# A change to a kernel

A Trainium2 kernel in raw Bass. Each change is traced through the code before it is run; then its result is given, and at the end why.

## The inputs

From the reference program:

~~~python
kernel_name = 'mk_metaformer_d2_conv_nchw256_r4_e4d76e'
~~~

The reference program's inputs, by name, type and shape:

~~~text
x: float32 [8, 64, 24, 24]
L0_conv_w11: float32 [32, 64]
L0_conv_g1: float32 [32]
L0_conv_b1: float32 [32]
L0_conv_m1: float32 [32]
L0_conv_v1: float32 [32]
L0_conv_w12: float32 [64, 496]
L0_conv_g2: float32 [64]
L0_conv_b2: float32 [64]
L0_conv_m2: float32 [64]
L0_conv_v2: float32 [64]
L0_conv_wfc: float32 [64, 128]
L0_conv_bfc: float32 [64]
L0_ffn_Wr: float32 [64, 8]
L0_ffn_br: float32 [8]
L0_ffn_W1: float32 [8, 64, 128]
L0_ffn_b1: float32 [8, 128]
L0_ffn_W2: float32 [8, 128, 64]
L0_ffn_b2: float32 [8, 64]
L0_ffn_gamma: float32 [64]
L0_ffn_beta: float32 [64]
L1_conv_w: float32 [64, 64, 3, 3]
L1_ffn_Wg: float32 [64, 8]
L1_ffn_bg: float32 [8]
L1_ffn_W1: float32 [8, 64, 256]
L1_ffn_b1: float32 [8, 256]
L1_ffn_W2: float32 [8, 256, 64]
L1_ffn_b2: float32 [8, 64]
~~~

## The kernel

This version passes the check below. Parts that the changes do not touch are left out, as marked.

~~~python
from contextlib import ExitStack
import numpy as np
import concourse.bass as bass
from concourse import mybir
BATCH, CH, HT, WD = 8, 64, 24, 24
PIX = HT * WD
MID = 32
EXP = 8
F0 = 128
F1 = 256
HID = F1 // 128
PAIRS = BATCH // 2
COLS = PAIRS * PIX
BANK = 384
TILE = 128
NT = COLS // TILE
NCH = COLS // BANK
GROUPS = 2
GCH = NCH // GROUPS
GCOLS = COLS // GROUPS
GN = 2 * NT // GROUPS
PIECES = 4
PIECE = BANK // PIECES
STATS = 3
STAT = BANK // STATS
HALFPIX = PIX // 2
ROWS = HT // 2
GT = 4
TAPS = 9
PADW = WD + 2
PADN = (HT + 2) * PADW
CAPACITY = -(-BATCH * PIX * 5 // (4 * EXP))
UNITS = EXP * HID
TEAM = 2
TEAMS = EXP // TEAM
BLOCKS = F1 // 64
# ... lines 37 to 39 left out
ALU = mybir.AluOpType
ACT = mybir.ActivationFunctionType
AX = mybir.AxisListType.X
EARLY = {
# ... lines 44 to 51 left out
LATE = {
# ... lines 53 to 55 left out
def places(table):
    out, at = {}, 0
    for name, n in table.items():
        out[name] = (at, at + n)
        at += n
    return out, at
def chunk(c):
    return slice(c * BANK, (c + 1) * BANK)
def chunks_for(p):
    return -(-(p + 1) * PIX // BANK)
def chunks_under(q):
    return -(-(SPANS[q][0] + SPANS[q][1]) // BANK)
def images_for(c):
    return -(-(c + 1) * BANK // PIX)
def images_in(c):
    return c * BANK // PIX
def pieces(c):
    out, a = [], c * BANK
    while a < (c + 1) * BANK:
        p, y0 = a // PIX, a % PIX // WD
        ny = min(HT - y0, ((c + 1) * BANK - a) // WD)
        out.append((p, y0, ny))
        a += ny * WD
    return out
RT_SUM, RT_L1, RT_SOFT1, RT_PICKED, RT_L2, RT_IDX, RT_HOT, RT_DIFF, RT_B1, RT_WD, RT_WB, RT_WDT, RT_B2 = 1, 3, 5, 11, 12, 13, 14, 16, 17, 20, 21, 23, 24
B1_AT, WEIGHT_AT, B2_AT = 400, 416, 432
GT_LOGITS, GT_APART, GT_ALL = 1, 10, 19
GATE_PIECES = 4
GATE_PIECE = BANK // GATE_PIECES
GATES_OUT = 16 * 2 * GATE_PIECES
FAR = 3e38
SPANS = [(0, 512), (512, 512), (1024, 512), (1536, 512), (2048, 256)]
STEPS = len(SPANS) * TEAMS * BLOCKS
RING = 2
HELD = 4
BOTH_FROM = 7
GATE_LOADS = [[(0, 2), (2, 4), (4, 8)]] + [[(0, 8)]] * (len(SPANS) - 1)
LN_BANK = [[6, 7, 5, 0, 1, 6], [7, 6, 7, 6, 7, 5]]
BATCHES = [[[0], [1, 2], [3, 4, 5]], [[0, 1, 2], [3, 4], [5]]] + [[[0, 1, 2], [3, 4, 5]]] * 3
ROWS_AT = [0, 3, 6, 6, 6]
SUMS_BANK = [[6, 7, 0], [7, 6, 5]]
AMP_BANK = [2, 3]
Y_BANK = [4, 0]
FC_BANK = [5, 1]
SLOTS = 8
TURNED_BANK = [5, 7]
GROUP_BANK = [0, 6]
CONV_PAIR = [1, 2, 3, 3]
LOGIT_BANK = [4, 6]
def batch_of(i, c):
    return next(b for b, cs in enumerate(BATCHES[i]) if c in cs)
ROOTED = [(0, 0), (0, 1), (0, 2), (1, 0), (1, 1), (1, 2), (2, 1), (3, 0), (3, 1), (4, 0)]
def rooted_by(i, b):
    return len([k for k in range(b + 1) if (i, k) in ROOTED])
def sums_bank(i, b):
    return SUMS_BANK[i][b] if i < 2 else ln_bank(i, BATCHES[i][b][1])
def same_bank(i, c):
    return max([k for k in range(c) if ln_bank(i, k) == ln_bank(i, c)], default=None)
def ln_bank(i, c):
    if (i, c) == (3, 2):
        return GROUP_BANK[1]
    return LN_BANK[i][c] if i < 2 else GROUP_BANK[c // GCH] + (c % GCH + i) % 2
def second_mixture():
    at = [(q, g, b) for q in range(len(SPANS)) for g in range(TEAMS) for b in range(BLOCKS)]
    out = [("hidden", *at[n]) for n in range(2)]
    for n in range(0, STEPS, 2):
        out += [("hidden", *at[k]) for k in range(n + 2, min(n + 4, STEPS))] + [("down", *at[k]) for k in (n, n + 1)]
    return out
ORDER = {
    "PE": """
# ... lines 126 to 132 left out
        hidden0 0, weights, hidden0 2, bias, down0 0 0, hidden0 4, down0 0 1, hidden0 6, down0 1 0, hidden0 8, down0 1 1, hidden0 10, root 2 0, down0 2 0, hidden0 12, down0 2 1, spread 2 0, spread 2 1, hidden0 14, spread 2 2,
        center 3 0, center 3 1, center 3 2, down0 3 0, down0 3 1, root 3 0, unread 3, root 2 1, spread 3 0, spread 3 1, spread 3 2, conv 0,
        spread 2 3, spread 2 4, conv 1, center 4 0, spread 2 5, center 3 3, center 4 1, center 4 2, center 3 4, root 4 0, center 3 5, unread 3, root 3 1,
        spread 4 0, spread 4 1, warm 2 1, spread 4 2, mix 1, logits 0 0, logits 0 1, mix 1, logits 0 2, mix 7, spread 3 3, spread 3 4,
        spread 3 5, mix 1, conv 2, mix 2, conv 3, mix 4, center 4 3, center 4 4, mix 2, center 4 5, mix 4, root 4 1, mix 6, spread 4 3, spread 4 4,
        mix 4, spread 4 5, mix 2, logits 1 0, logits 1 1, logits 1 2, mix 126,
    """,
    "ACT": """
        constants, moments 0 0, root 0 0, moments 0 1, moments 0 2, moments 0 3, root 0 1, amplify 0, moments 0 4, moments 0 5, root 0 2, amplify 1, amplify 2,
        l1 0, l1 1, products 0 3, amplify 3, products 1 3, fc 0, fc 1, amplify 4, l1 2, l1 3, products 2 3, amplify 5, products 3 3, fc 2, fc 3, moments 1 0,
        moments 1 1, moments 1 2, l1 4, l1 5, root 1 0, products 4 3, products 5 3, fc 4, fc 5, moments 1 3, moments 1 4, moments 1 5, root 1 1, root 1 2,
        router, hidden0 0, hidden0 1, hidden0 2, hidden0 3, hidden0 4, hidden0 5, hidden0 6, hidden0 7,
        hidden0 8, hidden0 9, moments 2 0, moments 2 1, moments 2 2, hidden0 10, hidden0 11, hidden0 12, hidden0 13, hidden0 14, hidden0 15, table 0,
        moments 3 0, square 3 1, square 3 2, copy 3 1, copy 3 2, moments 2 3, root 3 0, moments 2 4, moments 2 5, root 2 1, moments 4 0, square 3 3,
        moments 4 1, square 4 2, copy 4 2, copy 3 3, root 4 0, moments 3 4, moments 3 5, root 3 1, table 1, mix 3, gate 0 2, mix 7, moments 4 3, moments 4 4,
        moments 4 5, mix 10, gate 1 2, mix 60,
    """,
    "DVE": """
        constants, root 0 0, spread 0 0, root 0 1, spread 0 1, spread 0 2, l1 0, root 0 2, shifted 0, shifted 1, shifted 2, shifted 3, spread 0 3, spread 0 4,
        l1 1, shifted 4, shifted 5, spread 0 5, shifted 6, shifted 7, l1_split 0, shifted 8, shifted 9, l1_split 1, spread_l1 0, l1 2, shifted 10, shifted 11, shifted 12, shifted 13,
        shifted 14, shifted 15, shifted 16, shifted 17, shifted 18, shifted 19, shifted 20, l1 3, shifted 21, shifted 22, shifted 23, spread_l1 1, shifted 24,
        shifted 25, fc 0, l1_split 2, fc 1, l1_split 3, l1 4, shifted 26, shifted 27, shifted 28, shifted 29, shifted 30, shifted 31, shifted 32, spread_l1 2, spread_l1 3, shifted 33,
        shifted 34, shifted 35, shifted 36, shifted 37, fc 2, shifted 38, shifted 39, shifted 40, l1 5, shifted 41, shifted 42, shifted 43, shifted 44, l1_split 4,
        shifted 45, shifted 46, l1_split 5, shifted 47, root 1 0, fc 3, spread_l1 4, spread 1 0, spread_l1 5, spread 1 1, spread 1 2, fc 4, fc 5, center_w2, root 1 1, root 1 2,
        spread 1 3, spread 1 4, spread 1 5, router, select 0 1, select 1 0, down0 0 1, select 1 1, select 2 0, down0 1 1, select 2 1, select 3 0, root 2 0, spread 2 0, spread 2 1, spread 2 2, down0 2 1, select 3 1, down0 3 1, root 3 0, spread 3 0, spread 3 1, spread 3 2, root 2 1, conv 0, spread 2 3,
        spread 2 4, conv 1, spread 2 5, root 4 0, spread 4 0, spread 4 1, spread 4 2, root 3 1, gate 0 0, gate 0 1, gate 0 2, gate 0 3, turn_all 0,
        spread 3 3, spread 3 4, spread 3 5, conv 2, mix 1, conv 3, mix 1, root 4 1, mix 1, spread 4 3, spread 4 4, spread 4 5, mix 1, gate 1 0, gate 1 1,
        gate 1 2, gate 1 3, mix 1, turn_all 1, mix 15,
    """,
}
def order(engine):
    mix = iter([step for step in second_mixture()
                if engine == "PE" or (engine == "ACT" and step[0] == "hidden")
                or (engine == "DVE" and step[0] == "down" and step[3] == BLOCKS - 1)])
    out = []
    for entry in ORDER[engine].split(","):
        name, *at = entry.split() or [""]
        at = [int(a) for a in at]
# ... lines 171 to 175 left out
def build(nc, x, early_in, mix0_in, late_in, gates_hbm, out):
# ... lines 177 to 180 left out
    with ctx:
        def sb(name, shape, dt=F32):
            return ctx.enter_context(nc.sbuf_tensor(name, shape, dt))
        def sem(name):
            return ctx.enter_context(nc.semaphore(name))
# ... lines 186 to 188 left out
        def E(name, rows=128):
            return early[0:rows, at_e[name][0]:at_e[name][1]]
        def M(name, rows=128):
            return mix0[0:rows, at_m[name][0]:at_m[name][1]]
        def L(name, rows=128):
            return late[0:rows, at_l[name][0]:at_l[name][1]]
        X = sb("X", [128, COLS])
        D = sb("D", [128, COLS])
        Q = sb("Q", [128, COLS])
        N = sb("N", [128, COLS])
# ... lines 199 to 218 left out
        yraw = sb("yraw", [128, COLS])
        w1sel = sb("w1sel", [128, PAIRS, 2, F0])
        h0 = amp_flat[:, 0:COLS].rearrange("p (s n) -> p s n", s=4)
        tmp = [D[:, 0:512], D[:, 512:1024]]
        w2sum = sb("w2sum", [128, EXP + 1])
        imsum = sb("imsum", [128, 2, PAIRS])
        msum = sb("msum", [128, 2, BATCH])
        r8 = sb("r8", [8, 16, 8])
        pick = sb("pick", [8, 2, 8])
        pickv = sb("pickv", [8, 4])
        pickd = sb("pickd", [8, 2, BATCH, 2])
        pickb = sb("pickb", [128, BATCH * 2])
        picki = sb("picki", [1, BATCH * 2], I32)
        hot = sb("hot", [8, 2, BATCH * 2])
        b1sel = sb("b1sel", [128, BATCH * 2])
        best8 = sb("best8", [8, EXP])
        expert8 = sb("expert8", [8, EXP], mybir.dt.uint32)
        wdT = sb("wdT", [8, 8])
        b2sel = sb("b2sel", [128, PAIRS])
        w2sel = sb("w2sel", [128, BATCH, 2, CH])
        img = sb("img", [128, PAIRS, PADN])
        gB_odd = sb("gB_odd", [128, EXP * 512])
        lg, key, gcmp, gw, pick1 = (yraw[:, q * GN * EXP:(q + 1) * GN * EXP].rearrange("p (n e) -> p n e", e=EXP)
                                    for q in range(5))
        gmx = sb("gmx", [128, 3, GN])
        apart = sb("apart", [128, 4, GN])
        gw_wide = sb("gw_wide", [128, 2 * GCH * GATE_PIECE])
        gT = sb("gT", [128, 2 * GCH * GATE_PIECE])
        gB = [moved[:, :, :, :].rearrange("p s a n -> p (s a n)")[:, 0:EXP * 512].rearrange("p (e n) -> p e n", e=EXP),
              gB_odd[:, :].rearrange("p (e n) -> p e n", e=EXP)]
        h2 = [h1, h0]
        PS = ctx.enter_context(nc.psum_tensor("PS", [128, 8, 512], F32))
        def pair(k, n=BANK, lo=0, hi=128):
            return PS[lo:hi, 2 * k:2 * k + 2, 0:n]
        def psum(bank):
            return PS[:, bank, 0:BANK]
        def cols(t, c):
            return t[:, chunk(c)]
        def icols(t, p, lo=0, hi=128):
            return t[lo:hi, p * PIX:(p + 1) * PIX].rearrange("p (j n) -> p j n", j=2)
        def two(t):
            return t.rearrange("p (j n) -> p j n", j=2)
        x_in = [sem(f"x_in{i}") for i in range(PAIRS)]
        first_ld, rows_ld, early_ld, mix0_ld, late_ld = sem("first_ld"), sem("rows_ld"), sem("early_ld"), sem("mix0_ld"), sem("late_ld")
        filled, still, second_x = sem("filled"), sem("still"), sem("second_x")
# ... lines 264 to 266 left out
        root = sem("root")
        rows_zero, sel_zero, sel_done = sem("rows_zero"), sem("sel_zero"), sem("sel_done")
        LN = [{k: sem(f"ln{i}_{k}") for k in
               ("centered", "squared", "copied", "summed", "rooted", "inverted", "spread", "normed")}
              for i in range(5)]
        amp_mm, amp_done = sem("amp_mm"), sem("amp_done")
        moved_in = [sem(f"moved_in{i}") for i in range(SLOTS)]
        moved_sw = [sem(f"moved_sw{i}") for i in range(SLOTS)]
        l1_mm, l1_max, l1_inv, l1_sq, l1_bc = sem("l1_mm"), sem("l1_max"), sem("l1_inv"), sem("l1_sq"), sem("l1_bc")
        l1_high, l1_rows, half_done = sem("l1_high"), sem("l1_rows"), sem("half_done")
        turned_mm, gram_done, y_mm, y_copied = sem("turned_mm"), sem("gram_done"), sem("y_mm"), sem("y_copied")
        y_scaled, y_act, fc_mm, x1_done = sem("y_scaled"), sem("y_act"), sem("fc_mm"), sem("x1_done")
        rt, rt_pe, rt_act = sem("rt"), sem("rt_pe"), sem("rt_act")
        w2_less = sem("w2_less")
        first_w1, sel_w1, sel_w2 = sem("first_w1"), sem("sel_w1"), sem("sel_w2")
        f0_mm, f0_act, f0_out, f0_res = sem("f0_mm"), sem("f0_act"), sem("f0_out"), sem("f0_res")
        x2_done = sem("x2_done")
        img0 = sem("img0")
        conv_mm, x3_done = sem("conv_mm"), sem("x3_done")
        lg_mm, gt, gt_act = sem("lg_mm"), sem("gt"), sem("gt_act")
        wide_zero, gT_done = sem("wide_zero"), sem("gT_done")
        gates_out = [sem(f"gates_out{g}") for g in range(GROUPS)]
        gB_in = [[sem(f"gB_in{q}_{k}") for k in range(len(GATE_LOADS[q]))] for q in range(len(SPANS))]
        f1_mm, f1_act = sem("f1_mm"), sem("f1_act")
        f1_out, o_mul, o_add = sem("f1_out"), sem("o_mul"), sem("o_add")
        stored = sem("stored")
        def down_bank(m):
            return 6 if m >= BOTH_FROM and m % 2 else 4
        def ring(n):
            return (n + 1) % RING
        def hid(n, half):
            return h2[n // 2 % 2][:, 2 * (n % 2) + half, :]
        def hidden0_pair(n):
            return (0, 1, 3)[n % 3] if n < 10 else (1, 3)[n % 2]
        ov = out.rearrange("(h p) c y z -> h c p (y z)", h=2)
        xv = x.rearrange("(h p) c y z -> p h c (y z)", h=2)
        def landed_by(n):
            return 32 * ((n // GT + 1) // 2)
        def shift_group(queue, landed, c, t, parts):
            n = GT * c + t
            queue.wait_ge(amp_done, 2 * c + 2)
            if n >= SLOTS:
                queue.wait_ge(gram_done, 2 * (n - SLOTS) + 2)
            for s in parts:
                d = shift_of(t, s)
                rows = MID // 2 if d == MID // 2 else MID
                queue.dma_start(moved[MID * s:MID * s + rows, n % SLOTS, :, :], amp[64 * (s // 2) + d:64 * (s // 2) + d + rows, c, :, :]).then_inc(landed[n % SLOTS], 16)
        def chosen(engine, p, k, half):
            n = 2 * (2 * p + k) + half
            return engine.value_load(picki[0:1, n:n + 1], min_val=0, max_val=EXP - 1)
        def pick_w1(engine, p, k, half):
            rows = slice(64 * half, 64 * half + 64)
            e = chosen(engine, p, k, half)
            return engine.tensor_copy(w1sel[rows, p, k, :], M("w1").rearrange("p (e f) -> p e f", e=EXP)[rows, bass.ds(e, 1), :])
        block = ctx.enter_context(nc.Block())
        @block.sync
        def _(sp):
            sp.dma_start(X[0:64, 0:PIX], xv[0, 0]).then_inc(x_in[0], 16)
            sp.dma_start(early[:, 0:at_e["stat_rows"][0]], early_in[:, 0:at_e["stat_rows"][0]]).then_inc(first_ld, 16)
            sp.dma_start(early[:, at_e["stat_rows"][0]:at_e["l1_sum"][0]], early_in[:, at_e["stat_rows"][0]:at_e["l1_sum"][0]]).then_inc(rows_ld, 16)
            for p in range(2, PAIRS):
                sp.dma_start(X[0:64, p * PIX:(p + 1) * PIX], xv[p, 0]).then_inc(x_in[p], 16)
            sp.dma_start(early[:, at_e["l1_sum"][0]:], early_in[:, at_e["l1_sum"][0]:]).then_inc(early_ld, 16)
            sp.dma_start(mix0[:, :], mix0_in).then_inc(mix0_ld, 16)
            for c in range(NCH):
                for t in range(GT if c else 0):
                    shift_group(sp, moved_in, c, t, (0, 1))
            sp.wait_ge(moved_sw[(GT * NCH - 1) % SLOTS], landed_by(GT * NCH - 1))
            sp.dma_start(late[:, :], late_in).then_inc(late_ld, 16)
            def gates_to_hbm(g):
                sp.wait_ge(gT_done, g + 1)
                for half in range(2):
                    dst = gates_hbm[EXP * half:EXP * half + EXP, GCOLS * g:GCOLS * (g + 1)].rearrange("e (c k n) -> k e c n", k=GATE_PIECES, n=GATE_PIECE)
                    for k in range(GATE_PIECES):
                        src = gT[32 * k:32 * k + EXP, GCH * GATE_PIECE * half:GCH * GATE_PIECE * (half + 1)].rearrange("e (c n) -> e c n", n=GATE_PIECE)
                        sp.dma_start(dst[k], src).then_inc(gates_out[g], 16)
                sp.wait_ge(gates_out[g], GATES_OUT)
            def gates_over_channels(q):
                a, n = SPANS[q]
                for k, (e0, e1) in enumerate(GATE_LOADS[q]):
                    for half in range(2):
                        src = gates_hbm[EXP * half + e0:EXP * half + e1, a:a + n].unsqueeze(0).to_broadcast([64, e1 - e0, n])
                        sp.dma_start(gB[q % 2][64 * half:64 * half + 64, e0:e1, 0:n], src).then_inc(gB_in[q][k], 16)
            def store(q):
                a, n = SPANS[q]
                sp.wait_ge(o_add, EXP * (q + 1))
                count = 0
                for p in range(a // PIX, -(-(a + n) // PIX)):
                    lo, hi = max(a, p * PIX), min(a + n, (p + 1) * PIX)
                    for half in range(2):
                        if half == 0 or q < len(SPANS) - 1:
                            sp.dma_start(ov[half][:, p, lo - p * PIX:hi - p * PIX], X[64 * half:64 * half + 64, lo:hi]).then_inc(stored, 16)
                        count += 1
                return count
            gates_to_hbm(0)
            sp.wait_ge(f0_mm, 4 * PAIRS)
            gates_over_channels(0)
            gates_over_channels(1)
            gates_to_hbm(1)
            sent = 0
            for q in range(len(SPANS)):
                if q + 2 < len(SPANS):
                    sp.wait_ge(o_mul, EXP * (q + 1))
                    gates_over_channels(q + 2)
                sent += store(q)
            sp.wait_ge(stored, 16 * sent)
        @block.tensor
        def _(pe):
            spare = [(4, filled, 1)]
            def center(i, c):
                if i == 0:
                    pe.wait_ge(first_ld, 16)
                    for p in range(images_for(c)):
                        pe.wait_ge(x_in[p], 16 if p == 1 else 32)
                    if images_for(c) > 1:
                        pe.wait_ge(second_x, 16)
# ... lines 383 to 394 left out
                else:
# ... lines 396 to 398 left out
                    if i == 4:
                        pe.wait_ge(x3_done, images_for(c))
                        if g == 1:
                            pe.wait_ge(x3_done, PAIRS)
                    if k < 2 and i > 2:
                        pe.wait_ge(LN[i - 1]["normed"], GCH * g + k + 2)
                    if (i, c) == (3, 2):
                        pe.wait_ge(f0_act, 4 * PAIRS)
                    elif k == 2:
                        pe.wait_ge(LN[i]["squared"], c - 1)
                        pe.wait_ge(LN[i]["copied"], c - 1)
                pe.matmul(psum(ln_bank(i, c)), E("center"), X[:, chunk(c)], start=True, stop=True).then_inc(LN[i]["centered"], 1)
            def unread(n):
                bank, read, count = spare[-1]
                pe.wait_ge(filled, 1)
                pe.wait_ge(read, count)
                for _ in range(n):
                    pe.matmul(PS[:, bank, BANK:BANK + 128], fill[:, :], fill[:, :], start=len(spare) == 1, stop=True, skip_group_check=True)
            def warm(n, conv_read=0):
                pe.wait_ge(filled, 1)
                pe.wait_ge(first_ld, 16)
                pe.wait_ge(amp_done, 2 * NCH)
                if conv_read:
                    pe.wait_ge(x3_done, 1)
                for _ in range(n):
                    pe.matmul(PS[:, AMP_BANK[1], 0:256], fill[:, :], early[:, 0:256], start=True, stop=True, skip_group_check=True)
            def root_(i, b):
# ... lines 426 to 428 left out
                if i == 2:
                    pe.wait_ge(f0_act, (10, 4 * PAIRS)[b])
                for c in cs:
                    if i != 2 and ln_bank(i, c) == bank:
# ... lines 433 to 439 left out
                mm.then_inc(LN[i]["summed"], 1)
            def spread(i, c):
                b = batch_of(i, c)
                cs = BATCHES[i][b]
# ... lines 444 to 454 left out
                for k in range(STATS):
                    mm = pe.matmul(PS[:, ln_bank(i, c), k * STAT:(k + 1) * STAT], stat_sel[:, cs.index(c), k],
                                   rows[:, ROWS_AT[i] + b, :], start=True, stop=True, skip_group_check=True)
                mm.then_inc(LN[i]["spread"], 1)
            def amplify(c):
                pe.wait_ge(rows_ld, 16)
                pe.wait_ge(LN[0]["normed"], c + 1)
                if c > 0:
                    pe.wait_ge(amp_done, 2 * c)
                    pe.wait_ge(l1_max, c)
                for half in range(2):
                    q = slice(64 * half, 64 * half + 64)
                    pe.matmul(psum(AMP_BANK[half]), E("w11")[q], N[q, chunk(c)], start=True, stop=True).then_inc(amp_mm, 1)
            def l1(c):
                pe.wait_ge(early_ld, 16)
                pe.wait_ge(amp_done, 2 * c + 2)
                w = E("l1_sum").rearrange("p (k m) -> p k m", k=PIECES)
                for half in range(2):
                    for k in range(PIECES):
                        mm = pe.matmul(PS[32 * k:32 * k + 32, AMP_BANK[0], BANK:BANK + PIECE], w[:, half], amp[:, c, half, k * PIECE:(k + 1) * PIECE],
                                       start=half == 0, stop=half == 1, skip_group_check=True)
                mm.then_inc(l1_mm, 1)
                if c == NCH - 1:
                    spare.append((AMP_BANK[0], l1_max, NCH))
            def turned(t):
                pe.wait_ge(early_ld, 16)
                pe.wait_ge(amp_done, 2)
                pe.wait_ge(LN[0]["normed"], 3)
                w = E("turned").rearrange("p (t m) -> p t m", t=GT)[:, t]
                for half in range(2):
                    if t:
                        pe.wait_ge(gram_done, 2 * (t - 1) + half + 1)
                    pe.matmul(psum(TURNED_BANK[half]), w, amp[:, 0, half, :], start=True, stop=True).then_inc(turned_mm, 1)
# ... lines 488 to 513 left out
            def fc(c):
                pe.wait_ge(y_act, c + 1)
                pe.matmul(psum(FC_BANK[c % 2]), E("wfcx"), N[:, chunk(c)], start=True, stop=False)
                pe.matmul(psum(FC_BANK[c % 2]), E("wfcy"), yraw[:, chunk(c)], start=False, stop=True).then_inc(fc_mm, 1)
            def route_logits():
                pe.wait_ge(mix0_ld, 16)
                pe.wait_ge(rt, RT_SUM)
                for a in range(2):
                    mm = pe.matmul(PS[0:8, 4, 0:8], msum[:, a, :], M("wr"), start=a == 0, stop=a == 1)
                mm.then_inc(rt_pe, 1)
            def route_loads():
                pe.wait_ge(rt, RT_SOFT1)
                pe.matmul(PS[0:8, 4, 8:16], M("ones8", 8)[:, 0:8], r8[:, 4, :], start=True, stop=True).then_inc(rt_pe, 1)
            def route_picks():
                pe.wait_ge(rt, RT_PICKED)
                pe.matmul(PS[:, 4, 16:32], M("ones8", 8), pickd[:, 0, :, :].rearrange("p b c -> p (b c)"),
                          start=True, stop=True).then_inc(rt_pe, 1)
            def first_bias():
                pe.wait_ge(rt, RT_HOT)
                pe.matmul(PS[:, 5, B1_AT:B1_AT + 2 * BATCH], M("b1", 8), hot[:, 0, :], start=True, stop=True, skip_group_check=True).then_inc(rt_pe, 1)
            def weights():
                pe.wait_ge(rt, RT_WD)
                pe.matmul(PS[:, 5, WEIGHT_AT:WEIGHT_AT + 2 * BATCH], M("ones8", 8), pickd[:, 1, :, :].rearrange("p b c -> p (b c)"),
                          start=True, stop=True, skip_group_check=True).then_inc(rt_pe, 1)
            def bias():
                pe.wait_ge(rt, RT_WDT)
                pe.wait_ge(w2_less, 4)
                for half in range(2):
                    mm = pe.matmul(PS[64 * half:64 * half + 64, 5, B2_AT:B2_AT + PAIRS], M("b2", 8), wdT[:, PAIRS * half:PAIRS * half + PAIRS],
                                   start=True, stop=True, skip_group_check=True)
                mm.then_inc(rt_pe, 1)
            def hidden0(n):
                p, k = n // 4, n // 2 % 2
                if n % 2:
                    return
                pe.wait_ge(first_w1, 1)
                pe.wait_ge(sel_w1, 2 * (2 * p + k) + 1)
                pe.wait_ge(LN[1]["normed"], chunks_for(p))
                same = [m for m in range(n) for half in range(2) if hidden0_pair(m) == hidden0_pair(n + half)]
# ... lines 553 to 556 left out
                for j in range(2):
                    a = p * PIX + j * HALFPIX
                    for half in range(2):
                        q = slice(64 * half, 64 * half + 64)
                        mm = pe.matmul(PS[:, 2 * hidden0_pair(n + half) + j, 0:HALFPIX], w1sel[q, p, k, :], N[q, a:a + HALFPIX],
                                       start=True, stop=True)
                        if j == 1:
                            mm.then_inc(f0_mm, 1)
                if n == 0:
                    spare.append((4, rt, RT_IDX))
            def down0(p, k):
                pe.wait_ge(f0_act, 4 * p + 2 * k + 2)
                pe.wait_ge(sel_w2, 2 * (2 * p + k) + 2)
                if k == 0:
                    if p == 0:
                        pe.wait_ge(rt, RT_HOT)
                    else:
                        pe.wait_ge(f0_res, p)
                for j in range(2):
                    if (p, k, j) == (0, 0, 1):
                        pe.wait_ge(rt, RT_B2)
                    for half in range(2):
                        mm = pe.matmul(PS[64 * half:64 * half + 64, 4 + j, 0:HALFPIX], w2sel[:, PAIRS * half + p, k, :],
                                       h0[:, 2 * k + half, j * HALFPIX:(j + 1) * HALFPIX], start=k == 0, stop=k == 1,
                                       skip_group_check=True)
                mm.then_inc(f0_out, 1)
                if k == 1:
                    spare.append((4, f0_res, p + 1))
            def conv(p):
                pe.wait_ge(late_ld, 16)
                pe.wait_ge(LN[3]["normed"], chunks_for(p))
                if p == 0:
                    pe.wait_ge(f0_act, 4 * PAIRS)
                elif p == 1:
                    pe.wait_ge(f0_res, PAIRS)
                elif p == 2:
                    pe.wait_ge(LN[3]["normed"], NCH)
# ... lines 594 to 609 left out
            def logits(g, k):
                pe.wait_ge(late_ld, 16)
                pe.wait_ge(x3_done, PAIRS // GROUPS * (g + 1))
                pe.wait_ge(LN[4]["normed"], GCH * (g + 1) if g else k + 1)
                for half in range(2):
                    at = slice(64 * half, 64 * half + 64)
                    for n in range(GATE_PIECES):
                        a = (GCH * g + k) * BANK + n * GATE_PIECE
                        mm = pe.matmul(PS[32 * n:32 * n + 32, LOGIT_BANK[g] + half, k * GATE_PIECE:(k + 1) * GATE_PIECE], L("wg")[at],
                                       N[at, a:a + GATE_PIECE], start=True, stop=True, skip_group_check=True)
                if k == GCH - 1:
                    mm.then_inc(lg_mm, 1)
            def hidden(q, g, b):
# ... lines 623 to 626 left out
                if n < RING:
                    pe.wait_ge(x3_done, PAIRS // GROUPS)
                    if n == 1:
                        pe.wait_ge(LN[4]["normed"], GCH)
# ... lines 631 to 639 left out
            def down(q, g, b):
# ... lines 641 to 644 left out
                if b == 0:
# ... lines 646 to 648 left out
                    elif m == 0:
                        pe.wait_ge(x3_done, PAIRS // GROUPS)
                        pe.wait_ge(gt, GT_LOGITS)
                    else:
# ... lines 653 to 669 left out
        def _(act):
            def load_table(function):
                act.activation(unread[:, :], eps[:, 0:1], function)
            def constants():
                for p in range(PAIRS):
                    act.dma_start(X[64:128, p * PIX:(p + 1) * PIX], xv[p, 1]).then_inc(x_in[p], 16)
                act.wait_ge(epsset, 1)
                load_table(ACT.Sqrt)
                act.wait_ge(first_ld, 16)
                act.activation(bnw[:, 0:1], E("bn1")[:, 3:4], ACT.Sqrt, bias=eps[:, 1:2]).then_inc(bn_a, 1)
                act.activation(bnw[:, 4:5], E("bn2")[:, 3:4], ACT.Sqrt, bias=eps[:, 1:2]).then_inc(bn_a, 1)
            def moments(i, c):
                if i == 2:
                    act.wait_ge(f0_res, images_for(c))
                    act.activation(cols(Q, c), cols(D, c), ACT.Square).then_inc(LN[2]["squared"], 1)
                    return
                square(i, c)
                copy(i, c)
            def square(i, c):
                act.wait_ge(LN[i]["centered"], c + 1)
                act.activation(cols(Q, c), psum(ln_bank(i, c)), ACT.Square).then_inc(LN[i]["squared"], 1)
            def copy(i, c):
                act.wait_ge(LN[i]["centered"], c + 1)
                act.activation(cols(D, c), psum(ln_bank(i, c)), ACT.Copy).then_inc(LN[i]["copied"], 1)
            def root_(i, b):
                n = 32 * len(BATCHES[i][b])
                e = 0 if i in (0, 3) else 1
                act.wait_ge(LN[i]["summed"], b + 1)
                act.activation(roots[0:n, ROWS_AT[i] + b, :], PS[0:n, sums_bank(i, b), BANK:BANK + STAT], ACT.Sqrt,
                               bias=eps[0:n, e:e + 1]).then_inc(LN[i]["rooted"], 1)
                if (i, b) == (1, 2):
                    load_table(ACT.Exp)
            def table(function):
                load_table((ACT.Sqrt, ACT.Gelu)[function])
            def amplify(c):
                act.wait_ge(fold, 2)
                for half in range(2):
                    act.wait_ge(amp_mm, 2 * c + half + 1)
                    act.activation(amp[:, c, half, :], psum(AMP_BANK[half]), ACT.Relu, bias=bnw[:, 3:4],
                                   scale=bnw[:, 2:3]).then_inc(amp_done, 1)
            def l1(c):
                act.wait_ge(l1_inv, c + 1)
                act.activation(rl1sq[:, c % 2, :], rl1sq[:, c % 2, :], ACT.Square).then_inc(l1_sq, 1)
                act.wait_ge(l1_sq, c + 1)
                if c > 0:
                    act.wait_ge(l1_rows, c)
                act.activation(rl1high[:, :], rl1sq[:, c % 2, :], ACT.Copy, scale=E("stat_low")).then_inc(l1_high, 1)
            def products(c, t):
                if t == GT - 1:
                    act.wait_ge(y_mm, GT * (c + 1))
                    act.activation(cols(yraw, c), psum(Y_BANK[c % 2]), ACT.Copy).then_inc(y_copied, 1)
            def fc(c):
                act.wait_ge(y_scaled, c + 1)
                act.activation(cols(yraw, c), cols(yraw, c), ACT.Relu, bias=bnw[:, 7:8], scale=bnw[:, 6:7]).then_inc(y_act, 1)
            def router():
                act.wait_ge(rt, RT_L1)
                act.activation(r8[:, 3, :], r8[:, 0, :], ACT.Exp, bias=r8[:, 1, 0:1], accum_out=r8[:, 2, 0:1]).then_inc(rt_act, 1)
                act.wait_ge(rt, RT_L2)
                act.activation(r8[:, 7, :], r8[:, 6, :], ACT.Exp, accum_out=r8[:, 2, 1:2]).then_inc(rt_act, 1)
                load_table(ACT.Gelu)
                act.wait_ge(rt, RT_DIFF)
                act.activation(r8[:, 12, 1:2], r8[:, 12, 0:1], ACT.Tanh, scale=0.5).then_inc(rt_act, 1)
            def hidden0(n):
                p, k, half = n // 4, n // 2 % 2, n % 2
                act.wait_ge(f0_mm, n + 1)
                act.wait_ge(rt, RT_B1)
                if n >= 4:
                    act.wait_ge(f0_out, 2 * (p - 1) + k + 1)
                n_of = 2 * (PAIRS * half + p) + k
                act.activation(two(h0[:, 2 * k + half, :]), pair(hidden0_pair(n), HALFPIX), ACT.Gelu,
                               bias=b1sel[:, n_of:n_of + 1]).then_inc(f0_act, 1)
            def gate(g, k):
                if k == 2:
                    act.wait_ge(gt, GT_ALL * g + GT_APART)
                    act.activation(apart[:, 1, :], apart[:, 0, :], ACT.Tanh, scale=0.5).then_inc(gt_act, 1)
            def hidden(q, g, b):
                n = (TEAMS * q + g) * BLOCKS + b
                w = SPANS[q][1]
                act.wait_ge(late_ld, 16)
                if n < HELD:
                    act.wait_ge(f0_out, 2 * PAIRS)
                else:
                    act.wait_ge(f1_out, n - HELD + 1)
                act.wait_ge(f1_mm, n + 1)
                act.activation(h2[n // 2 % 2][:, 2 * (n % 2):2 * (n % 2) + 2, 0:w], pair(ring(n), w), ACT.Gelu,
                               bias=L("b1")[:, BLOCKS * g + b:BLOCKS * g + b + 1]).then_inc(f1_act, 1)
# ... lines 756 to 763 left out
            act.wait_ge(o_add, EXP * len(SPANS))
            act.dma_start(ov[1][:, PAIRS - 1, a - (PAIRS - 1) * PIX:], X[64:128, a:a + n]).then_inc(stored, 16)
        @block.gpsimd
        def _(pool):
            pool.dma_start(X[0:64, PIX:2 * PIX], xv[1, 0]).then_inc(second_x, 16)
            pool.memset(stat_sel[:, :, :, :].bitcast(F32), 0.0).then_inc(sel_zero, 1)
            pool.memset(img[:, :, :].rearrange("p b n -> p (b n)"), 0.0).then_inc(img0, 1)
            pool.wait_ge(sel_zero, 1)
            pool.wait_ge(img0, 1)
            pool.wait_ge(rows_ld, 16)
            for j in range(GCH):
                one = slice(32 * j, 32 * j + 32)
                pool.tensor_copy(stat_sel[one, j], E("stat_rows")[one].rearrange("p (k m) -> p k m", k=STATS)).then_inc(sel_done, 1)
            pool.wait_ge(sel_done, GCH)
            pool.wait_ge(early_ld, 16)
            pool.tensor_copy(half_sel[:, :, :], E("half_rows").rearrange("p (k m) -> p k m", k=PIECES)).then_inc(half_done, 1)
            for c in range(1, NCH):
                for t in range(GT):
                    behind = GT * c + t - 2
                    if behind >= GT:
                        pool.wait_ge(moved_in[behind % SLOTS], landed_by(behind))
                    if (c, t) == (1, GT - 1):
                        pool.wait_ge(still, 1)
                    shift_group(pool, moved_sw, c, t, (2, 3))
            pool.wait_ge(img0, 1)
            pool.memset(gw_wide[:, :], 0.0).then_inc(wide_zero, 1)
            pool.wait_ge(wide_zero, 1)
            pool.wait_ge(mix0_ld, 16)
            pool.wait_ge(rt, RT_IDX)
            for n in range(1, 4 * PAIRS):
                pick_w1(pool, n // 4, n // 2 % 2, n % 2).then_inc(sel_w1, 1)
        @block.vector
        def _(ve):
            ve.memset(eps[:, 0:1], 1e-6)
            ve.memset(eps[:, 1:2], 1e-5).then_inc(epsset, 1)
            ve.memset(fill[:, :], 0.0).then_inc(filled, 1)
            ve.memset(rows[:, :, :].bitcast(F32), 0.0).then_inc(rows_zero, 1)
            ve.wait_ge(rows_zero, 1)
            last = moved[MID * 3:MID * 4, :, :, :].rearrange("p (r t) h n -> p t r (h n)", t=GT)
            ve.memset(last[:, GT - 1], 0.0).then_inc(still, 1)
            step = {}
            def then(ins, s=rt):
                ins.then_inc(s, 1)
                step[s.name] = step.get(s.name, 0) + 1
                ve.wait_ge(s, step[s.name])
# ... lines 809 to 843 left out
            def high_and_low(i, b, n, y):
                then(ve.tensor_scalar(high[0:n], y, E("stat_low")[0:n], None, ALU.mult), root)
                ve.tensor_tensor(rows[0:n, ROWS_AT[i] + b, :], y, high[0:n].bitcast(F32), ALU.subtract).then_inc(LN[i]["inverted"], 1)
            def spread(i, c):
                ve.wait_ge(LN[i]["spread"], c + 1)
                if i == 2:
                    ve.wait_ge(f0_res, images_for(c))
# ... lines 851 to 875 left out
            def l1(c):
                ve.wait_ge(l1_mm, c + 1)
                if c > 0:
                    ve.wait_ge(l1_inv, c)
                if c > 1:
                    ve.wait_ge(l1_bc, c - 1)
                ve.tensor_scalar(rl1[:, :], PS[0:32 * PIECES, AMP_BANK[0], BANK:BANK + PIECE], 1e-12, None, ALU.max).then_inc(l1_max, 1)
                ve.wait_ge(l1_max, c + 1)
                q = rl1sq[:, c % 2, :]
                ve.reciprocal(q, rl1[:, :]).then_inc(l1_inv, 1)
            def l1_split(c):
                ve.wait_ge(l1_high, c + 1)
                if c > 1:
                    ve.wait_ge(l1_bc, c - 1)
                ve.tensor_tensor(rl1rows[:, c % 2, :], rl1sq[:, c % 2, :], rl1high[:, :].bitcast(F32), ALU.subtract).then_inc(l1_rows, 1)
# ... lines 891 to 905 left out
            def spread_l1(c):
                ve.wait_ge(y_copied, c + 1)
                ve.wait_ge(l1_bc, c + 1)
                ve.tensor_tensor(cols(yraw, c), psum(FC_BANK[c % 2]), cols(yraw, c), ALU.mult).then_inc(y_scaled, 1)
            def fc(c):
                ve.wait_ge(fc_mm, c + 1)
                ve.scalar_tensor_tensor(out=cols(X, c), in0=psum(FC_BANK[c % 2]), scalar=E("bfc"), in1=cols(X, c),
                                        op0=ALU.add, op1=ALU.add).then_inc(x1_done, 1)
            def center_w2():
                ve.wait_ge(mix0_ld, 16)
                w2 = M("w2").rearrange("p (e n) -> p e n", e=EXP)
                ve.tensor_reduce(w2sum[:, 0:EXP], w2, AX, ALU.add).then_inc(w2_less, 1)
                ve.tensor_reduce(w2sum[0:8, EXP:EXP + 1], M("b2", 8), AX, ALU.add).then_inc(w2_less, 1)
                ve.wait_ge(w2_less, 2)
                ve.scalar_tensor_tensor(out=w2, in0=w2sum[:, 0:EXP].unsqueeze(2).to_broadcast([128, EXP, CH]), scalar=-1.0 / CH,
                                        in1=w2, op0=ALU.mult, op1=ALU.add).then_inc(w2_less, 1)
                ve.scalar_tensor_tensor(out=M("b2", 8), in0=w2sum[0:8, EXP:EXP + 1].to_broadcast([8, CH]), scalar=-1.0 / CH,
                                        in1=M("b2", 8), op0=ALU.mult, op1=ALU.add).then_inc(w2_less, 1)
            def router():
                ve.wait_ge(mix0_ld, 16)
# ... lines 926 to 956 left out
                then(ve.tensor_scalar(hot[:, 0, :], PS[0:8, 4, 16:32], M("mine", 8), None, ALU.is_equal))
                assert step[rt.name] == RT_HOT
                pick_w1(ve, 0, 0, 0).then_inc(first_w1, 1)
                ve.wait_ge(rt_act, 2)
                then(ve.reciprocal(r8[:, 1, 2:3], r8[:, 2, 1:2]))
                then(ve.tensor_scalar(r8[:, 12, 0:1], r8[:, 7, 1:2], r8[:, 7, 0:1], r8[:, 1, 2:3], ALU.subtract, ALU.mult))
                assert step[rt.name] == RT_DIFF
                ve.wait_ge(rt_pe, 4)
                then(ve.tensor_copy(b1sel[:, :], PS[:, 5, B1_AT:B1_AT + 2 * BATCH]))
                assert step[rt.name] == RT_B1
                experts = [chosen(ve, 0, 0, half) for half in range(2)]
                ve.wait_ge(rt_act, 3)
                for k in range(2):
                    then(ve.tensor_scalar(pickv[:, 2 + k:3 + k], r8[:, 12, 1:2], (-0.5, 0.5)[k], 0.5, ALU.mult, ALU.add))
                then(ve.tensor_tensor(pickd[:, 1, :, :], diag, weight.unsqueeze(1).to_broadcast(wide), ALU.mult))
                assert step[rt.name] == RT_WD
                ve.wait_ge(rt_pe, 5)
                then(ve.tensor_copy(pickb[:, :], PS[:, 5, WEIGHT_AT:WEIGHT_AT + 2 * BATCH]))
                assert step[rt.name] == RT_WB
                then(ve.tensor_tensor(hot[:, 1, :], hot[:, 0, :], pickb[0:8, :], ALU.mult))
                then(ve.tensor_reduce(wdT[:, :], hot[:, 1, :].rearrange("p (b k) -> p b k", k=2), AX, ALU.add))
                assert step[rt.name] == RT_WDT
                for half in range(2):
                    pick_w2(0, 0, half, experts[half])
                ve.wait_ge(rt_pe, 6)
                then(ve.tensor_copy(b2sel[:, :], PS[:, 5, B2_AT:B2_AT + PAIRS]))
                assert step[rt.name] == RT_B2
            def pick_w2(p, k, half, e):
                b = PAIRS * half + p
                w2 = M("w2").rearrange("p (e n) -> p e n", e=EXP)
                ve.tensor_scalar(w2sel[:, b, k, :], w2[:, bass.ds(e, 1), :], pickb[:, 2 * b + k:2 * b + k + 1], None, ALU.mult).then_inc(sel_w2, 1)
            def select(p, k):
                for half in range(2):
                    pick_w2(p, k, half, chosen(ve, p, k, half))
            def down0(p, k):
                if k == 1:
                    ve.wait_ge(f0_out, 2 * p + 2)
                    ve.scalar_tensor_tensor(out=icols(D, p), in0=pair(2, HALFPIX), scalar=b2sel[:, p:p + 1],
                                            in1=icols(N, p), op0=ALU.add, op1=ALU.add).then_inc(f0_res, 1)
            def conv(p):
                ve.wait_ge(conv_mm, p + 1)
                for j in range(2):
                    a = p * PIX + j * HALFPIX
                    for lo, hi in ([(0, 128)], [(0, 64), (64, 128)])[j]:
                        o = 64 * j - lo if j else 0
                        last = ve.scalar_tensor_tensor(out=X[lo:hi, a:a + HALFPIX], in0=PS[o:o + hi - lo, 2 * CONV_PAIR[p] + j, 0:HALFPIX],
                                                       scalar=1.0 / TAPS, in1=X[lo:hi, a:a + HALFPIX], op0=ALU.mult, op1=ALU.add)
                last.then_inc(x3_done, 1)
# ... lines 1005 to 1046 left out
            def turn_all(g):
                ve.transpose(gT[:, :], gw_wide[:, :]).then_inc(gT_done, 1)
                ve.wait_ge(gT_done, g + 1)
# ... lines 1050 to 1075 left out
def halves(a):
    return np.concatenate([a, a], axis=0)
def column(v):
    return np.reshape(v, (-1, 1))
def blockdiag(a):
    out = np.zeros((128, 128), np.float32)
    out[0:64, 0:64] = a
    out[64:128, 64:128] = a
    return out
def pack(table, parts):
    at, n = places(table)
    out = np.zeros((128, n), np.float32)
    for name, (a, b) in at.items():
        part = np.asarray(parts[name])
        part = part.reshape(part.shape[0], -1)
        out[0:part.shape[0], a:b] = part
    return out
def shift_of(t, s):
    return GT * t + s + 1
def gram_weights(w12):
    first, second = np.triu_indices(MID, k=1)
    number = np.zeros((MID, MID), np.int64)
    number[first, second] = np.arange(len(first))
    out = np.zeros((128, GT, CH), np.float32)
    for t in range(GT):
        for s in range(4):
            d = shift_of(t, s)
            for i in range(MID if d < MID // 2 else MID // 2):
                j = (i + d) % MID
                out[MID * s + i, t] = w12[:, number[min(i, j), max(i, j)]]
    return out
# ... lines 1107 to 1110 left out
        for half in range(2):
# ... lines 1112 to 1117 left out
        for half in range(2):
# ... lines 1119 to 1170 left out
def kernel(**inputs):
    import concourse.bacc as bacc
    from concourse.bass_utils import run_bass_kernel_spmd
    v = {name: np.asarray(a) for name, a in inputs.items()}
    early, mix0, late = packed(v)
    arrays = {"x_in": np.ascontiguousarray(v["x"]), "early_in": early, "mix0_in": mix0, "late_in": late}
    nc = bacc.Bacc("TRN2", target_bir_lowering=False, num_devices=1)
    aps = [nc.dram_tensor(name, a.shape, F32, kind="ExternalInput").ap() for name, a in arrays.items()]
    out = nc.dram_tensor("out", (BATCH, CH, HT, WD), F32, kind="ExternalOutput").ap()
    gates_hbm = nc.dram_tensor("gates_hbm", (2 * EXP, COLS), F32, kind="Internal").ap()
    build(nc, *aps, gates_hbm, out)
    return run_bass_kernel_spmd(nc, [arrays], core_ids=[0]).results[0]["out"]
~~~

## The check

Each version is built for the chip and then run in the instruction-level simulator with its race detector on. The run must end, and the outputs must be finite and agree with the reference within bounds. A version can fail by a data race, a semaphore race, a deadlock, NaN or inf, wrong values, a read of memory that it has not written, or a refusal by the build. The simulator fills memory that was never written with NaN and refuses most reads of bytes that still belong to an earlier tile.

## Change 1, to the kernel above

~~~diff
--- before.py
+++ after.py
@@ -154,7 +154,7 @@
         shifted 25, fc 0, l1_split 2, fc 1, l1_split 3, l1 4, shifted 26, shifted 27, shifted 28, shifted 29, shifted 30, shifted 31, shifted 32, spread_l1 2, spread_l1 3, shifted 33,
         shifted 34, shifted 35, shifted 36, shifted 37, fc 2, shifted 38, shifted 39, shifted 40, l1 5, shifted 41, shifted 42, shifted 43, shifted 44, l1_split 4,
         shifted 45, shifted 46, l1_split 5, shifted 47, root 1 0, fc 3, spread_l1 4, spread 1 0, spread_l1 5, spread 1 1, spread 1 2, fc 4, fc 5, center_w2, root 1 1, root 1 2,
-        spread 1 3, spread 1 4, spread 1 5, router, select 0 1, select 1 0, down0 0 1, select 1 1, select 2 0, down0 1 1, select 2 1, select 3 0, root 2 0, spread 2 0, spread 2 1, spread 2 2, down0 2 1, select 3 1, down0 3 1, root 3 0, spread 3 0, spread 3 1, spread 3 2, root 2 1, conv 0, spread 2 3,
+        spread 1 3, spread 1 4, spread 1 5, router, select 0 1, select 1 0, down0 0 1, select 1 1, select 2 0, down0 1 1, select 2 1, root 2 0, spread 2 0, spread 2 1, spread 2 2, down0 2 1, down0 3 1, root 3 0, spread 3 0, spread 3 1, spread 3 2, root 2 1, conv 0, spread 2 3,
         spread 2 4, conv 1, spread 2 5, root 4 0, spread 4 0, spread 4 1, spread 4 2, root 3 1, gate 0 0, gate 0 1, gate 0 2, gate 0 3, turn_all 0,
         spread 3 3, spread 3 4, spread 3 5, conv 2, mix 1, conv 3, mix 1, root 4 1, mix 1, spread 4 3, spread 4 4, spread 4 5, mix 1, gate 1 0, gate 1 1,
         gate 1 2, gate 1 3, mix 1, turn_all 1, mix 15,
@@ -236,6 +236,7 @@
         wdT = sb("wdT", [8, 8])
         b2sel = sb("b2sel", [128, PAIRS])
         w2sel = sb("w2sel", [128, BATCH, 2, CH])
+        w2last = sb("w2last", [128, 4, CH])
         img = sb("img", [128, PAIRS, PADN])
         gB_odd = sb("gB_odd", [128, EXP * 512])
         lg, key, gcmp, gw, pick1 = (yraw[:, q * GN * EXP:(q + 1) * GN * EXP].rearrange("p (n e) -> p n e", e=EXP)
@@ -278,7 +279,7 @@
         y_scaled, y_act, fc_mm, x1_done = sem("y_scaled"), sem("y_act"), sem("fc_mm"), sem("x1_done")
         rt, rt_pe, rt_act = sem("rt"), sem("rt_pe"), sem("rt_act")
         w2_less = sem("w2_less")
-        first_w1, sel_w1, sel_w2 = sem("first_w1"), sem("sel_w1"), sem("sel_w2")
+        first_w1, sel_w1, sel_w2, sel_w2p, copied_w2 = sem("first_w1"), sem("sel_w1"), sem("sel_w2"), sem("sel_w2p"), sem("copied_w2")
         f0_mm, f0_act, f0_out, f0_res = sem("f0_mm"), sem("f0_act"), sem("f0_out"), sem("f0_res")
         x2_done = sem("x2_done")
         img0 = sem("img0")
@@ -566,7 +567,10 @@
                     spare.append((4, rt, RT_IDX))
             def down0(p, k):
                 pe.wait_ge(f0_act, 4 * p + 2 * k + 2)
-                pe.wait_ge(sel_w2, 2 * (2 * p + k) + 2)
+                if p < PAIRS - 1:
+                    pe.wait_ge(sel_w2, 2 * (2 * p + k) + 2)
+                else:
+                    pe.wait_ge(sel_w2p, 2 * k + 2)
                 if k == 0:
                     if p == 0:
                         pe.wait_ge(rt, RT_HOT)
@@ -792,6 +796,18 @@
             pool.wait_ge(rt, RT_IDX)
             for n in range(1, 4 * PAIRS):
                 pick_w1(pool, n // 4, n // 2 % 2, n % 2).then_inc(sel_w1, 1)
+            pool.wait_ge(sel_w1, 4 * PAIRS - 1)
+            pool.wait_ge(w2_less, 4)
+            pool.wait_ge(rt, RT_WB)
+            w2 = M("w2").rearrange("p (e n) -> p e n", e=EXP)
+            p = PAIRS - 1
+            for k in range(2):
+                for half in range(2):
+                    b = PAIRS * half + p
+                    e = chosen(pool, p, k, half)
+                    pool.tensor_copy(w2last[:, 2 * k + half, :], w2[:, bass.ds(e, 1), :]).then_inc(copied_w2, 1)
+                    pool.wait_ge(copied_w2, 2 * k + half + 1)
+                    pool.tensor_scalar(w2sel[:, b, k, :], w2last[:, 2 * k + half, :], pickb[:, 2 * b + k:2 * b + k + 1], None, ALU.mult).then_inc(sel_w2p, 1)
         @block.vector
         def _(ve):
             ve.memset(eps[:, 0:1], 1e-6)
~~~

### Trace

1. Hunks in order.
 - DVE order: `select 3 0` and `select 3 1` removed. Touches `w2sel` for p = 3 and `sel_w2`.
 - Buffer `w2last` [128, 4, CH] added, 4*64*4 = 1024 bytes per partition.
 - Semaphores `sel_w2p` and `copied_w2` added.
 - PE `down0`: p < 3 waits on `sel_w2`, p = 3 waits on `sel_w2p` for 2*k+2.
 - Pool tail: waits on `sel_w1`, `w2_less` and `rt`, then four rounds of `value_load`, `tensor_copy` into `w2last`, a wait, and `tensor_scalar` into `w2sel`.

2. Do the remaining DVE increments of `sel_w2` satisfy PE? `router` calls `pick_w2(0, 0, half, ...)` twice: values 1, 2. The remaining selects are 0 1, 1 0, 1 1, 2 0, 2 1, each adding two: 4, 6, 8, 10, 12. PE waits 2*(2p+k)+2: (0,0) needs 2, (1,0) needs 6, (2,1) needs 12. All are met, and each is the value reached when exactly that (p, k) is done. No printed wait asks for 14 or 16 any more.

3. What else did the removed selects order? They held no `wait_ge`, only value loads and scaled copies. PE formerly learned of DVE progress through them. `down0(3, 0)` still has `pe.wait_ge(f0_res, p)` with p = 3, met by DVE `down0 2 1`. In the DVE list that step lies behind `root 2 0` and `spread 2 0..2`, hence behind the place of the old `select 3 0`. The old `select 3 1` stood right after `down0 2 1`, with nothing but itself between. So PE's knowledge of other DVE work is unchanged: PSUM pair 2 (banks 4, 5) was read by `down0 2 1` before `f0_res` reached 3.

4. DVE neighbours that are now adjacent: `select 2 1` then `root 2 0`; `down0 2 1` then `down0 3 1`. `down0 3 1` waits `f0_out` for 2*3+2 = 8 and writes `icols(D, 3)`; `down0 2 1` writes `icols(D, 2)`, a disjoint range. It reads `b2sel`, written through `then` in `router`. Parts of `root` and `spread` are left out; the printed start of `spread` waits on its own `LN` semaphore and on `f0_res`.

5. Pool indices. p = 3. Rounds (k, half):
 - (0,0): b = 3, `chosen` reads picki column 2*(6+0)+0 = 12, slot 0, pickb column 6.
 - (0,1): b = 7, picki 13, slot 1, pickb column 14.
 - (1,0): b = 3, picki 14, slot 2, pickb column 7.
 - (1,1): b = 7, picki 15, slot 3, pickb column 15.
 `pick_w2` used `b = PAIRS * half + p` and column `2 * b + k`, the same numbers. PE reads `w2sel[:, PAIRS * half + p, k, :]`, i.e. b = 3 and 7. Values are the same product in fp32.

6. Is every input ready?
 - `picki`: `pool.wait_ge(rt, RT_IDX)` comes before the w1 loop. It is already the source for n = 12..15 there.
 - `M("w2")`: loaded under `mix0_ld`, then rewritten in place by `center_w2`. Its four increments of `w2_less` are two reductions, a wait for 2, then the rewrite of `w2` (3) and of `b2` (4). `pool.wait_ge(w2_less, 4)` covers all. No printed line writes `w2` afterwards, and the DVE selects only read it.
 - `pickb`: the weights are copied by `then(ve.tensor_copy(pickb[:, :], PS[:, 5, WEIGHT_AT:...]))`, asserted as RT_WB. `pool.wait_ge(rt, RT_WB)` waits for 21. Could 21 be met by a different increment? `rt` is raised by DVE through `then`, which waits after each one, so 21 names this copy. Could `pickb` be written later? The following printed steps RT_WDT and RT_B2 write `hot`, `wdT`, `b2sel` only.

7. Pool to Pool through SBUF. The Trainium skill's GPSIMD page warns that consecutive Pool instructions are not a barrier between the cores. The copy writes `w2last[:, 2k+half, :]` and the scale reads it. Between them stands `pool.wait_ge(copied_w2, 2 * k + half + 1)`: 1, 2, 3, 4, equal to the number of copies issued. Each round has its own slot of four, so no copy overwrites a slot that an unfinished scale reads. The next round's copy may run beside the earlier scale, on different bytes.

8. Are PE's waits on `sel_w2p` sound? Only the four Pool scales raise it. (3,0) waits 2: rounds (0,0) and (0,1), exactly k = 0. (3,1) waits 4. A third scale cannot stand in for the second: Pool is one FIFO engine and the third scale is preceded by `pool.wait_ge(copied_w2, 3)`, whose copy is behind the second scale on the same cores. That is also the pattern of `sel_w1`, with increments from one engine only. Each Pool scale writes all 128 partitions, and completion needs all eight cores, so the increment covers the whole operand.

9. Write conflicts in `w2sel`: DVE writes b in 0..2 and 4..6; Pool writes 3 and 7. No overlap, and no previous writer or reader of 3 and 7 exists.

10. Is there a cycle? Pool's new waits need: `sel_w1` at 15, which counts its own n = 1..15 (15 = 4*4-1), already issued. `w2_less` 4 comes from `center_w2`, before `router` in the DVE list. `rt` 21 needs `rt_pe` 5, from PE `weights`, which sits after `hidden0 0` and before `hidden0 2`. `hidden0 0` needs `first_w1`, which DVE raises in `router` right after RT_HOT, and `sel_w1` at 1, which Pool gives in the w1 loop, before its new waits. `hidden0` for even n up to 14 needs at most 2*7+1 = 15, also before them. So `weights` never needs Pool's tail. `down0 3 0` on PE then waits for the tail, and the tail needs nothing later of PE. Some `hidden0` lines are left out, but the change does not touch them. No cycle. Pool has no printed work behind the tail.

11. Legality. `tensor_copy` takes [128, 64] from [128, 1, 64] with `bass.ds(e, 1)`, the same rank difference as `pick_w1` on Pool. `tensor_scalar` has an SBUF fp32 output, SBUF input and a [128, 1] SBUF scalar; no PSUM operand appears, which the Trainium skill's PSUM page would forbid. Local names `p`, `w2`, `b`, `e` in the Pool function shadow nothing that its printed lines use earlier. `chosen` bounds e to 0..7, within the 8 blocks of `w2`.

12. Resources. Printed semaphores come to roughly 130 with the two new ones, below the 256 on the core, of which some are reserved. The SBUF growth is 1 KiB; the total cannot be formed because lines 199 to 218 are left out.

13. Weighing: counts, indices, ordering and engine rules all close. The riskiest new access is Pool's read of `pickb`, a buffer that `router` fills late; it closes at `pool.wait_ge(rt, RT_WB)`. Next is the `w2last` read, closed by the `copied_w2` wait. The residual doubt is the unseen SBUF total and the unprinted part of `order`. The forecast is that the version passes.

Verdict before the run: it passes the check (chance of passing: 92 in 100).

### Result

The version passed the check. It also gave the right result on a Trainium2 chip.

## Why change 1 passed

A near version failed with a data race:

~~~text
RaceCondition: Serialization hazard (Pool instruction with Q7 core 0 reading SBUF partitions 64-79 then Pool instruction with Q7 core 4 reading SBUF partitions 64-79): the earlier instruction is Pool instruction #67 and engine Pool is only synchronized with Pool instructions through #53 when the current instruction issues; two Q7 cores both reading, or both writing, the same 16 SBUF partitions at the same time can corrupt data and hang the Pool engine (seen on trn2 hardware). Make the Pool engine wait for the earlier instruction's completion before it issues the current one.
Earlier instruction:
[cut]
~~~

From that version to this one (the hunks that bear on the fault; 4 others are left out):

~~~diff
--- before.py
+++ after.py
@@ -800,9 +797,16 @@
             for n in range(1, 4 * PAIRS):
                 pick_w1(pool, n // 4, n // 2 % 2, n % 2).then_inc(sel_w1, 1)
+            pool.wait_ge(sel_w1, 4 * PAIRS - 1)
             pool.wait_ge(w2_less, 4)
             pool.wait_ge(rt, RT_WB)
+            w2 = M("w2").rearrange("p (e n) -> p e n", e=EXP)
+            p = PAIRS - 1
             for k in range(2):
                 for half in range(2):
-                    pick_w2(pool, PAIRS - 1, k, half, chosen(pool, PAIRS - 1, k, half)).then_inc(sel_w2p, 1)
+                    b = PAIRS * half + p
+                    e = chosen(pool, p, k, half)
+                    pool.tensor_copy(w2last[:, 2 * k + half, :], w2[:, bass.ds(e, 1), :]).then_inc(copied_w2, 1)
+                    pool.wait_ge(copied_w2, 2 * k + half + 1)
+                    pool.tensor_scalar(w2sel[:, b, k, :], w2last[:, 2 * k + half, :], pickb[:, 2 * b + k:2 * b + k + 1], None, ALU.mult).then_inc(sel_w2p, 1)
         @block.vector
         def _(ve):
~~~

The easiest place to break is the border between two widths on Pool. `pick_w1` uses `rows = slice(64 * half, 64 * half + 64)`; with half = 1 its operands start at partition 64. Q7 cores count from the operand's start, so core 0 reads partitions 64-79. The new `tensor_copy` covers all 128 partitions from start 0, so there core 4 reads 64-79. Pool does not hold an instruction back until every core has finished the one before.

`pool.wait_ge(sel_w1, 4 * PAIRS - 1)` closes this: the loop makes 15 increments and the wait asks for 15, so every pick is complete before a full-width instruction issues.

The near version lacks that line. Its picks ran on into full-width `pick_w2(pool, ...)`, and the message reports core 0, then core 4, both reading 64-79, with Pool synchronized only through #53 while the earlier instruction is #67. Likely the pair is a half = 1 pick and the first full-width `tensor_scalar`; the message names no buffer. The deciding rule comes from the message; the skill page only warns that consecutive Pool instructions are no barrier.

The later full-width instructions give every core the same partitions. The read of `w2last` after its write has `pool.wait_ge(copied_w2, 2 * k + half + 1)`. Whether the split into copy and scale was needed for this hazard is not run.

The trace in hindsight. The forecast was right, but the central risk was not seen. Step 10 takes the `sel_w1` wait at 15 only as a question of deadlock and never asks what it protects. Step 13 says "The riskiest new access is Pool's read of `pickb`"; the riskiest is the first full-width Pool access after the half-width picks, closed by the wait for 15. Step 7 compares cores only between the new copy and scale, not across that border. The other counts stand on recount: `sel_w2` ends at 12, RT_WB is 21, `rt_pe` 5 comes from `weights`, and the printed semaphores are about 130. The pass settles the unseen SBUF total and the unprinted part of `order`.

To carry over. When a full-width Pool instruction is added behind Pool instructions whose operands start at partition 64, check for a completion wait on the last of those, even if they share no bytes with it, because different Q7 cores then serve the same 16 partitions.
